# A change to a kernel

A Trainium2 kernel in raw Bass. Each change is traced through the code before it is run; then its result is given, and at the end why.

## The inputs

The reference program's inputs, by name, type and shape:

~~~text
x: float32 [4, 512, 512]
fside_BxSxS_0: float32 [4, 512, 512]
cond_512: float32 [4, 128]
L0_cond_w: float32 [512]
L0_cond_u: float32 [512]
L0_ffn_router_weight: float32 [64, 512]
L0_ffn_router_bias: float32 [64]
L0_ffn_expert_bias: float32 [64, 512]
L1_cond_w: float32 [512]
L1_cond_u: float32 [512]
L1_ffn_lut: float32 [16]
L1_ffn_gate_idx: int32 [1376, 512]
L1_ffn_up_idx: int32 [1376, 512]
L1_ffn_down_idx: int32 [512, 1376]
~~~

## The kernel

This version passes the check below. Parts that the changes do not touch are left out, as marked.

~~~python
from contextlib import ExitStack
import concourse.bass as bass
from concourse import mybir
F32 = mybir.dt.float32
F32R = mybir.dt.float32r
I32 = mybir.dt.int32
I16 = mybir.dt.int16
U8 = mybir.dt.uint8
ALU = mybir.AluOpType
ACT = mybir.ActivationFunctionType
P = 128
B, T, C = 4, 512, 512
CC = C // P
E = 64
TT = T // P
F = 1376
FJ = -(-F // P)
FLAST = F - (FJ - 1) * P
WJ = 3 * CC * P
SB = CC * P
NS = FJ * WJ // SB
HU = 2 * CC
KMAX = 30.0
EXP_KMAX = 1.0686474581524463e13
DEN_MIN = 1e-8
BIT0 = 0x20
TAKEN = -3.0e38
def build(nc, x, k, cond, w, u, router_w, router_b, expert_b, lut, idx, y):
    ctx = ExitStack()
    with ctx:
        def sb(name, shape, dt=F32, into=ctx):
            return into.enter_context(nc.sbuf_tensor(name, shape, dt))
        def ps(name):
            return ctx.enter_context(nc.psum_tensor(name, [P, T], F32))
        def sem(name):
            return ctx.enter_context(nc.semaphore(name))
        x1_dram = nc.dram_tensor("x1_scratch", (B, CC, P, T), F32, kind="Internal").ap()
        xh = sb("xh", [P, CC, T], F32R)
        xl = sb("xl", [P, CC, T], F32R)
        base1 = sb("base1", [P, CC, T])
        act_h = [sb(f"act_h{p}", [P, T]) for p in range(2)]
        hh = [sb(f"hh{p}", [P, T], F32R) for p in range(2)]
        hl = [sb(f"hl{p}", [P, T], F32R) for p in range(2)]
        rw = sb("rw", [P, CC, E])
        rb = sb("rb", [P, E])
# ... lines 46 to 72 left out
        lut_diff = sem("lut_diff")
        round_done = sem("round_done")
        go = sem("go")
        held = {n: sem(f"held_{n}") for n in ("act", "dve", "pool", "pe", "sp")}
        idx_in = [sem("idx_in0"), sem("idx_in1")]
        idx_narrow = sem("idx_narrow")
        bits03_ready = sem("bits03_ready")
        bits12_ready = sem("bits12_ready")
        leaves_act = sem("leaves_act")
        leaves_pool = sem("leaves_pool")
        pairs_done = sem("pairs_done")
        fours_done = sem("fours_done")
        weight_full = sem("weight_full")
        weight_hi = sem("weight_hi")
        weight_lo = sem("weight_lo")
        y_out = sem("y_out")
        names = """k_ahead k_in0 k_in1 x_in0 x_in1 x_in2 x_in3 xb_in0 xb_in1 x1_out0 x1_out1 x1_back cur_ready k_capped ek_ready ekv_ready
            e_ready e_capped t0_ready den_scans den_part num_scans num_half den_sum num_sum den_ready lifted num_full ln_done
            recip_done newton quotient ratio_done base0_ready logits_done l0_chain top_done exps_done picked picked_t
            pick_done spread_done mix_done mix_half mixed x1_ready t1_ready base1_ready x_hi x_lo gate_done up_done
            silu_done h_full h_hi h_lo down_done bank_done down_used""".split()
        S = {n: sem(n) for n in names}
        nums = sorted(s.num for s in S.values())
        assert nums == list(range(nums[0], nums[0] + len(nums)))
        cleared = range(nums[0], nums[-1] + 1)
        def hold(eng, name, s, value):
            eng.wait_ge(s, value)
            eng.sem_inc(held[name], 1)
        def begin_round(eng, name, n):
            if not isinstance(n, int) or n > 0:
                hold(eng, name, go, n)
        def end_round(eng):
            eng.drain().then_inc(round_done, 1)
        def next_round(sp):
            sp.wait_ge(round_done, 4)
            sp.sem_clear(cleared)
            sp.sem_clear(round_done)
            sp.sem_inc(go, 1)
        k_first = [[sem(f"k_first{r}{c}") for c in range(CC)] for r in range(2)]
        x1_first = [sem(f"x1_first{c}") for c in range(CC)]
        x_first = [[sem(f"x_first{r}{c}") for c in range(CC)] for r in range(2)]
        v = dict(locals())
        block_first(nc, v)
        v["wh"] = sb("wh", [P, FJ, WJ], F32R)
        v["wl"] = sb("wl", [P, FJ, WJ], F32R)
        block_lookup(nc, v)
        block_rounds(nc, v, [("loop", 2, B - 2), (B, B - 1, None)])
def row(a, b, c):
    return a.rearrange("b c p t -> (b c p) t")[bass.ds((b * CC + c) * P, P), :]
class Products:
    def __init__(self, nc, v):
        self.nc, self.S = nc, v["S"]
        self.v = v
    def exact(self, out, terms):
        ops = [(a, m) for (ah, al, mh, ml) in terms for (a, m) in ((ah, mh), (al, mh), (ah, ml))]
        for n, (a, m) in enumerate(ops):
            ins = self.nc.tensor.matmul(out, a, m, start=n == 0, stop=n == len(ops) - 1)
        return ins
    def into_hidden(self, j, off, out):
        wh, wl, xh, xl = (self.v[n] for n in ("wh", "wl", "xh", "xl"))
        return self.exact(out, [(wh[:, j, off + c * P:off + (c + 1) * P], wl[:, j, off + c * P:off + (c + 1) * P],
                                 xh[:, c, :], xl[:, c, :]) for c in range(CC)])
    def gate(self, pe, j):
        if j >= 1:
            pe.wait_ge(self.S["silu_done"], j)
        self.into_hidden(j, 0, self.v["ps_g"][:, :]).then_inc(self.S["gate_done"], 1)
    def up(self, pe, j):
        if j >= 1:
            pe.wait_ge(self.S["h_full"], j)
        self.into_hidden(j, CC * P, self.v["ps_u"][:, :]).then_inc(self.S["up_done"], 1)
    def down(self, pe, j):
        wh, wl, hh, hl, ps_d = (self.v[n] for n in ("wh", "wl", "hh", "hl", "ps_d"))
        pe.wait_ge(self.S["h_lo"], j + 1)
        K = P if j < FJ - 1 else FLAST
        for c in range(CC):
            s = slice((2 * CC + c) * P, (2 * CC + c + 1) * P)
            for n, (a, m) in enumerate(((wh, hh), (wl, hh), (wh, hl))):
                ins = self.nc.tensor.matmul(ps_d[c][:, :], a[0:K, j, s], m[j % 2][0:K, :],
                                            start=(j == 0 and n == 0), stop=(j == FJ - 1 and n == 2))
            if j == FJ - 1:
                ins.then_inc(self.S["bank_done"], 1)
        if j < FJ - 1:
            ins.then_inc(self.S["down_done"], 1)
    def silu(self, wait, j, q, reused):
        wait(self.S["gate_done"], j + 1)
        if reused:
            wait(self.S["h_lo"], j - 1)
        self.nc.scalar.activation(self.v["act_h"][q][:, :], self.v["ps_g"][:, :],
                                  ACT.Silu).then_inc(self.S["silu_done"], 1)
    def hidden(self, wait, j, q):
        wait(self.S["silu_done"], j + 1)
        wait(self.S["up_done"], j + 1)
        h = self.v["act_h"][q][:, :]
        self.nc.vector.tensor_tensor(h, h, self.v["ps_u"][:, :], ALU.mult).then_inc(self.S["h_full"], 1)
    def split_hi(self, wait, j, q, reused):
        wait(self.S["h_full"], j + 1)
        if reused:
            wait(self.S["down_done"], j - 1)
        self.nc.scalar.activation(self.v["hh"][q][:, :], self.v["act_h"][q][:, :],
                                  ACT.Copy).then_inc(self.S["h_hi"], 1)
    def split_lo(self, wait, j, q):
        wait(self.S["h_hi"], j + 1)
        self.nc.gpsimd.tensor_tensor(self.v["hl"][q][:, :], self.v["act_h"][q][:, :],
                                     self.v["hh"][q][:, :].bitcast(F32), ALU.subtract).then_inc(self.S["h_lo"], 1)
    def fetch_x1(self, sp, b, x1b):
        for c in range(CC):
            sp.dma_start(x1b[c][:, :], row(self.v["x1_dram"], b, c)).then_inc(self.S["x1_back"], 16)
    def store_y(self, sp, b, x1b):
        for c in range(CC):
            sp.wait_ge(self.S["down_used"], c + 1)
            sp.dma_start(row(self.v["y"], b, c), x1b[c][:, :]).then_inc(self.v["y_out"], 16)
    def add_x1(self, dve, x1b):
        dve.wait_ge(self.S["x1_back"], 16 * CC)
        for c in range(CC):
            dve.wait_ge(self.S["bank_done"], c + 1)
            self.nc.vector.tensor_tensor(x1b[c][:, :], x1b[c][:, :], self.v["ps_d"][c][:, :],
                                         ALU.add).then_inc(self.S["down_used"], 1)
    def input_hi(self, act, after_products, fresh):
        if after_products:
            act.wait_ge(self.S["up_done"], FJ)
        for c in range(CC):
            if fresh:
                act.wait_ge(self.S["base1_ready"], c + 1)
            self.nc.scalar.activation(self.v["xh"][:, c, :], self.v["base1"][:, c, :],
                                      ACT.Copy).then_inc(self.S["x_hi"], 1)
    def input_lo(self, eng, of, chunks):
        for c in chunks:
            eng.wait_ge(self.S["x_hi"], c + 1)
            of.tensor_tensor(self.v["xl"][:, c, :], self.v["base1"][:, c, :], self.v["xh"][:, c, :].bitcast(F32),
                             ALU.subtract).then_inc(self.S["x_lo"], 1)
def block_first(nc, v):
    sb, S, begin_round, end_round, next_round = (v[n] for n in "sb S begin_round end_round next_round".split())
    (x, k, x1_dram, rw, rb, eb, ones, ident, u_in, dec, osc2, base1, xh, xl) = (
        v[n] for n in "x k x1_dram rw rb eb ones ident u_in dec osc2 base1 xh xl".split())
    ps_a, ps_b, k_first, x_first = (v[n] for n in "ps_a ps_b k_first x_first".split())
    ps_den, ps_num, ps_mix = [v["ps_g"], v["ps_u"]], v["ps_d"][0:2], v["ps_d"][2:4]
    R2 = 2
    U = R2 * HU
    NQ = 4
    def unit(u):
        r, i = divmod(u, HU)
        return r, i, i % CC, i // CC
    def chunk_at(u):
        if u < U and unit(u)[3] == 0:
            return unit(u)[0], unit(u)[2]
    HALVED = [u for u in range(U) if unit(u)[3] == 1 or unit(u)[0] >= 1]
    MIXED = {1: (0,), 2: (1,), 3: (2,), 4: (3,)}
    BASE1 = {5: (0, 1), 6: (2, 3)}
    HIGH = {6: (0, 1), 7: (2, 3)}
    LOW = {7: (0,), 8: (1,), 9: (2,), 10: (3,)}
    def tail(table, u, behind=0):
        return [(r, c) for r in range(R2) for c in table.get(u - HU * (r + 1) + 1 - behind, ())]
    with ExitStack() as tmp:
        def t(name, shape, dt=F32):
            return sb(f"{name}_first", shape, dt, tmp)
# ... lines 228 to 234 left out
        eu, ev, fd, bd, fn, bn, den, rec, dr, quo = ([t(f"{n}{q}", [P, T]) for q in range(NQ)] for n in
                                                     "eu ev fd bd fn bn den rec dr quo".split())
        logits, marked, exps, picked = (t(n, [P, TT, E]) for n in "logits marked exps picked".split())
        picked_t = t("picked_t", [E, T])
        top8 = t("top8", [P, TT, 8])
# ... lines 240 to 242 left out
        block = tmp.enter_context(nc.Block())
        def gate_base1(S, eng, of, r, c):
            eng.wait_ge(S["t1_ready"], r * CC + c + 1)
            eng.wait_ge(S["ratio_done"], (r + 1) * HU)
            of.tensor_tensor(base1_of[r][:, c, :], base0[r][:, c, :], base1_of[r][:, c, :],
                             ALU.mult).then_inc(S["base1_ready"], 1)
        @block.sync
        def _(sp):
            def load(a, dst, sems, r, c):
                sp.dma_start(dst[r][c][:, :], row(a, r, c)).then_inc(sems[r][c], 16)
# ... lines 253 to 272 left out
        def _(act):
            def ek_of(r, c):
                act.wait_ge(S["k_capped"], r * CC + c + 1)
                nc.scalar.activation(ek[c][:, :], ek[c][:, :], ACT.Exp).then_inc(S["ek_ready"], 1)
            def eu_of(u):
                r, i, c, layer = unit(u)
                act.wait_ge(k_first[r][c], 16)
                if u >= NQ:
                    act.wait_ge(S["den_sum"], u - NQ + 1)
                    act.wait_ge(S["lifted"], u - NQ + 1)
                n = layer * CC + c
                nc.scalar.activation(eu[u % NQ][:, :], kb[r][c][:, :], ACT.Exp,
                                     bias=u_in[:, n:n + 1]).then_inc(S["e_ready"], 1)
            def sigmoid_x(r):
                for c in range(CC):
                    act.wait_ge(x_first[r][c], 16)
                    nc.scalar.activation(base0[r][:, c, :], xb[r][c][:, :], ACT.Sigmoid).then_inc(S["t0_ready"], 1)
            def sigmoid_x1(r, c):
                act.wait_ge(S["x1_ready"], r * CC + c + 1)
                nc.scalar.activation(base0[r][:, c, :], x1s[c][:, :], ACT.Sigmoid).then_inc(S["t1_ready"], 1)
# ... lines 293 to 338 left out
            end_round(act)
        @block.gpsimd
        def _(pool):
            def refine(u):
                q = u % NQ
                pool.wait_ge(S["recip_done"], u + 1)
                if u >= NQ:
                    pool.wait_ge(S["ratio_done"], u - NQ + 1)
                nc.gpsimd.tensor_tensor(dr[q][:, :], den[q][:, :], rec[q][:, :], ALU.mult).then_inc(S["newton"], 1)
            def weigh(r, c):
                pool.wait_ge(k_first[r][c], 16)
                pool.wait_ge(S["ek_ready"], r * CC + c + 1)
                if r >= 1:
                    pool.wait_ge(S["num_scans"], 2 * (HU * (r - 1) + CC + c + 1))
                nc.gpsimd.tensor_tensor(ekv[c][:, :], ek[c][:, :], kb[r][c][:, :], ALU.mult).then_inc(S["ekv_ready"], 1)
            def gate_base0(u):
                r, i, c, layer = unit(u)
                if layer == 0:
                    pool.wait_ge(S["ratio_done"], u + 1)
                    pool.wait_ge(S["t0_ready"], r * CC + c + 1)
                    nc.gpsimd.tensor_tensor(base0[r][:, c, :], base0[r][:, c, :], quo[u % NQ][:, :],
                                            ALU.mult).then_inc(S["base0_ready"], 1)
            def lower(u):
                for r1, c1 in tail(LOW, u):
                    if r1 == 0:
                        pool.wait_ge(S["x_hi"], c1 + 1)
                        nc.gpsimd.tensor_tensor(xl[:, c1, :], base1_of[0][:, c1, :], xh[:, c1, :].bitcast(F32),
                                                ALU.subtract).then_inc(S["x_lo"], 1)
            constants_pool(nc, v, pool)
            weigh(0, 0)
            for u in range(U):
# ... lines 370 to 374 left out
                if u >= NQ:
                    pool.wait_ge(S["num_sum"], u - NQ + 1)
                nc.gpsimd.tensor_tensor(ev[q][:, :], eu[q][:, :], kb[r][c][:, :], ALU.mult).then_inc(S["lifted"], 1)
                if u in HALVED:
                    pool.wait_ge(S["num_scans"], 2 * (u + 1))
                    nc.gpsimd.tensor_tensor(fn[q][:, 0:T - 1], fn[q][:, 0:T - 1], bn[q][:, 0:T - 1],
                                            ALU.add).then_inc(S["num_half"], 1)
                if chunk_at(u + 1):
# ... lines 383 to 389 left out
            for c1 in range(CC):
                gate_base1(S, pool, nc.gpsimd, R2 - 1, c1)
            end_round(pool)
        @block.tensor
        def _(pe):
            def add(out, m, n, first, last):
                return nc.tensor.matmul(out[:, 0:n], ident[:, :], m[:, 0:n], start=first, stop=last)
            def total_den(u):
                q, out = u % NQ, ps_den[u % 2]
                pe.wait_ge(S["den_scans"], 2 * u + 2)
                if u >= 2:
                    pe.wait_ge(S["den_ready"], u - 1)
                add(out, fd[q], T, True, False)
                add(out, bd[q], T - 1, False, False)
                pe.wait_ge(S["e_capped"], u + 1)
                add(out, eu[q], T, False, True).then_inc(S["den_sum"], 1)
            def total_num(u):
                r, i, c, layer = unit(u)
                q, out = u % NQ, ps_num[u % 2]
                if u in HALVED:
                    pe.wait_ge(S["num_half"], HALVED.index(u) + 1)
                else:
                    pe.wait_ge(S["num_scans"], 2 * u + 2)
                if u >= 2:
# ... lines 414 to 419 left out
            def mix(r, c):
                n = r * CC + c
                if c == 0:
                    pe.wait_ge(S["picked_t"], r + 1)
                    nc.tensor.matmul(ps_a[:, :], ones[0:E, :], picked_t[:, :], start=True,
                                     stop=True).then_inc(S["spread_done"], 1)
                if n >= 2:
                    pe.wait_ge(S["x1_ready"], n - 1)
                add(ps_mix[c % 2], xb[r][c], T, True, False)
                nc.tensor.matmul(ps_mix[c % 2][:, :], eb[:, c * P:(c + 1) * P], picked_t[:, :], start=False,
                                 stop=True).then_inc(S["mix_done"], 1)
# ... lines 431 to 453 left out
            end_round(pe)
        @block.vector
        def _(dve):
            V = nc.vector
            def cap(r, c):
                dve.wait_ge(k_first[r][c], 16)
                if r >= 1:
                    dve.wait_ge(S["den_scans"], 2 * (HU * (r - 1) + CC + c + 1))
                    dve.wait_ge(S["ekv_ready"], CC * (r - 1) + c + 1)
                V.tensor_scalar(ek[c][:, :], kb[r][c][:, :], KMAX, None, ALU.min).then_inc(S["k_capped"], 1)
            def scan_pair(src, fwd, bwd, d, done):
                V.tensor_tensor_scan(fwd[:, :], d.to_broadcast([P, T]), src[:, :], 0.0, ALU.mult,
                                     ALU.add).then_inc(done, 1)
                V.tensor_tensor_scan(bwd[:, T - 2::-1], src[:, T - 1:0:-1], d.to_broadcast([P, T - 1]), 0.0, ALU.add,
                                     ALU.mult).then_inc(done, 1)
            def guard(u):
                dve.wait_ge(S["den_sum"], u + 1)
                if u >= NQ:
                    dve.wait_ge(S["newton"], u - NQ + 1)
                V.tensor_scalar(den[u % NQ][:, :], ps_den[u % 2][:, :], DEN_MIN, None,
                                ALU.max).then_inc(S["den_ready"], 1)
            def finish(u):
# ... lines 476 to 485 left out
                dst = (quo[q][:, :], base1_of[r][:, c, :])[layer]
                V.scalar_tensor_tensor(out=dst, in0=dr[q][:, :], scalar=2.0, in1=quo[q][:, :], op0=ALU.subtract,
                                       op1=ALU.mult).then_inc(S["ratio_done"], 1)
            def mixture(r, c):
                n = r * CC + c
                dve.wait_ge(S["spread_done"], r + 1)
                V.tensor_tensor(base0[r][:, c, :], base0[r][:, c, :], ps_a[:, :], ALU.mult).then_inc(S["mix_half"], 1)
                dve.wait_ge(S["mix_half"], n + 1)
                dve.wait_ge(S["mix_done"], n + 1)
                if r >= 1:
                    dve.wait_ge(v["x1_first"][c], 16 * r)
                V.tensor_tensor(x1s[c][:, :], base0[r][:, c, :], ps_mix[c % 2][:, :], ALU.add).then_inc(S["x1_ready"], 1)
            chain = [0]
            def link(ins):
                chain[0] += 1
                ins.then_inc(S["l0_chain"], 1)
            def linked():
                dve.wait_ge(S["l0_chain"], chain[0])
# ... lines 504 to 517 left out
            def weigh_top():
                dve.wait_ge(S["exps_done"], r + 1)
                link(V.reciprocal(zinv[:, :], zsum[:, :]))
                linked()
                link(V.tensor_tensor(picked[:, :, :], marked[:, :, :], exps[:, :, :], ALU.mult))
                linked()
                V.tensor_tensor(picked[:, :, :], picked[:, :, :], zinv[:, :, None].to_broadcast([P, TT, E]),
                                ALU.mult).then_inc(S["picked"], 1)
# ... lines 526 to 564 left out
def take_bits03(V, v, p):
    V.tensor_scalar(v["bits03"][p][:, :], v["idx16"][p][:, :], 5, 0x100 + BIT0, ALU.logical_shift_left,
                    ALU.bitwise_and).then_inc(v["bits03_ready"], 1)
def narrow_idx(nc, v, p):
    nc.scalar.activation(v["idx16"][p][:, :], v["idx_sb"][p][:, :], ACT.Copy).then_inc(v["idx_narrow"], 1)
def block_lookup(nc, v):
    sb = v["sb"]
    (idx, wh, wl, lut_in, lut_d, hold) = (v[n] for n in "idx wh wl lut_in lut_d hold".split())
    (idx_in, idx_narrow, bits03_ready, bits12_ready, leaves_act, leaves_pool, pairs_done, fours_done, weight_full,
     weight_hi, weight_lo) = (v[n] for n in ("idx_in idx_narrow bits03_ready bits12_ready leaves_act leaves_pool "
                                             "pairs_done fours_done weight_full weight_hi weight_lo").split())
    begin_round, end_round, next_round = v["begin_round"], v["end_round"], v["next_round"]
    prod = Products(nc, v)
    ROUND = 1
    ACT_LEAVES = ((2, 4, 1, 0), (2, 4, 1, 0), (2, 4, 6, 1, 0))
    POOL_LEAVES = ((3, 5, 6, 7), (3, 5, 6, 7), (3, 5, 7))
    with ExitStack() as tmp:
# ... lines 582 to 586 left out
        def leaf(p, n):
            return odd[n // 2] if n % 2 else even[p][n // 2]
        def bit(p, n):
            pair = (bits12 if n in (1, 2) else bits03)[p][:, :].bitcast(U8).rearrange("p (n two) -> p n two", two=2)
            return pair[:, :, n // 2]
        wh_flat = wh[:, :, :].rearrange("p j n -> p (j n)")
# ... lines 593 to 595 left out
        def chunks(eng, step):
            def chunk(j, q):
                for part in range(3):
                    step(3 * j + part, (3 * q + part) % 2, j, q, part)
            for j in range(3):
                chunk(j, j % 2)
            with eng.Fori(0, (FJ - 3) // 2) as it:
                for jj in range(2):
                    chunk(2 * it + (3 + jj), 1 - jj)
        def at_least(j, n):
            return not isinstance(j, int) or j >= n
        @block.sync
        def _(sp):
            begin_round(sp, "sp", ROUND)
            def step(s, p, j, q, part):
                if isinstance(s, int) and s == 6:
                    prod.fetch_x1(sp, 0, x1b)
                    load_k_ahead(v, sp, 2)
                sp.wait_ge(idx_narrow, s + 1)
                sp.dma_start(idx_sb[p][:, :], idx_flat[bass.ds((s + 2) * P, P), :]).then_inc(idx_in[p], 16)
# ... lines 616 to 620 left out
            next_round(sp)
        def leaves(wait, of, s, p, which, done, each):
            wait(bits03_ready, s + 1)
            for n in which:
                sm, count = ((pairs_done, 4 * s - 4 + (n + 1) // 2) if n % 2 else
                             (weight_full, s - 1) if n else (weight_lo, s - 1))
                if not isinstance(count, int) or (count > 0 and s > 0):
                    wait(sm, count)
                args = (leaf(p, n)[:, :], bit(p, 0))
                if of is nc.scalar:
                    ins = of.activation(*args, ACT.Identity, bias=lut_in[:, 2 * n:2 * n + 1],
                                        scale=lut_d[:, n:n + 1])
                else:
                    ins = of.tensor_scalar(*args, lut_d[:, n:n + 1], lut_in[:, 2 * n:2 * n + 1], ALU.mult, ALU.add)
                if each or n == which[-1]:
                    ins.then_inc(done, 1)
        @block.scalar
        def _(act):
            def wait(sm, val):
                hold(act, "act", sm, val)
            def narrow(s, p):
                wait(idx_in[p], 8 * (s - p) + 16)
                narrow_idx(nc, v, p)
            begin_round(act, "act", ROUND)
            leaves(wait, nc.scalar, 0, 0, ACT_LEAVES[0], leaves_act, False)
            def step(s, p, j, q, part):
                leaves(wait, nc.scalar, s + 1, 1 - p, ACT_LEAVES[(part + 1) % 3], leaves_act, False)
                if isinstance(s, int) and s == 2:
                    nc.scalar.preload_act_table_set("silu_and_others")
                if part == 2:
                    prod.silu(wait, j, q, at_least(j, 2))
                if part == 0 and at_least(j, 1):
                    prod.split_hi(wait, j - 1, 1 - q, at_least(j, 3))
                wait(bits12_ready, s + 1)
                narrow(s + 2, p)
                wait(weight_full, s + 1)
                nc.scalar.activation(wh_flat[:, bass.ds(s * SB, SB)], leaf(p, 0)[:, :],
                                     ACT.Copy).then_inc(weight_hi, 1)
            chunks(act, step)
            prod.split_hi(wait, FJ - 1, (FJ - 1) % 2, True)
            prod.input_hi(act, True, fresh=False)
            end_round(act)
        @block.gpsimd
        def _(pool):
            def wait(sm, val):
                hold(pool, "pool", sm, val)
            begin_round(pool, "pool", ROUND)
            leaves(wait, nc.gpsimd, 0, 0, POOL_LEAVES[0], leaves_pool, True)
            def step(s, p, j, q, part):
                leaves(wait, nc.gpsimd, s + 1, 1 - p, POOL_LEAVES[(part + 1) % 3], leaves_pool, True)
                if part == 1 and at_least(j, 1):
                    prod.split_lo(wait, j - 1, 1 - q)
                wait(weight_hi, s + 1)
                nc.gpsimd.tensor_tensor(wl_flat[:, bass.ds(s * SB, SB)], leaf(p, 0)[:, :],
                                        wh_flat[:, bass.ds(s * SB, SB)].bitcast(F32), ALU.subtract).then_inc(weight_lo, 1)
            chunks(pool, step)
            prod.split_lo(wait, FJ - 1, (FJ - 1) % 2)
            prod.input_lo(pool, nc.gpsimd, (0, 2))
            end_round(pool)
        @block.tensor
        def _(pe):
            begin_round(pe, "pe", ROUND)
            for j in range(FJ):
                pe.wait_ge(weight_lo, 3 * j + 1)
                prod.gate(pe, j)
                pe.wait_ge(weight_lo, 3 * j + 2)
                prod.up(pe, j)
                if j >= 1:
                    prod.down(pe, j - 1)
            pe.wait_ge(weight_lo, 3 * FJ)
            prod.down(pe, FJ - 1)
            end_round(pe)
        @block.vector
        def _(dve):
            V = nc.vector
            def wait(sm, val):
                hold(dve, "dve", sm, val)
            def select(p, a, n):
                return V.copy_predicated(leaf(p, a)[:, :], bit(p, n), leaf(p, a + (1 << (n - 1)))[:, :])
            def take_bits12(s, p):
                V.tensor_scalar(bits12[p][:, :], idx16[p][:, :], 6, 0x180, ALU.logical_shift_left,
                                ALU.bitwise_and).then_inc(bits12_ready, 1)
            begin_round(dve, "dve", ROUND)
            take_bits12(0, 0)
            def step(s, p, j, q, part):
                wait(bits12_ready, s + 1)
                wait(leaves_act, s + 1)
                select(p, 0, 1).then_inc(pairs_done, 1)
                wait(idx_narrow, s + 2)
                if at_least(s, 1):
                    wait(weight_full, s)
                take_bits03(V, v, 1 - p)
                of_pool = [sum(map(len, POOL_LEAVES[:m])) for m in range(4)]
                for a in (2, 4, 6):
                    wait(leaves_pool, j * of_pool[3] + of_pool[part] + POOL_LEAVES[part].index(a + 1) + 1)
                    select(p, a, 1).then_inc(pairs_done, 1)
                wait(pairs_done, 4 * s + 2)
                select(p, 0, 2).then_inc(fours_done, 1)
                if part == 0 and at_least(j, 1):
                    prod.hidden(wait, j - 1, 1 - q)
                wait(pairs_done, 4 * s + 4)
                select(p, 4, 2).then_inc(fours_done, 1)
                take_bits12(s + 1, 1 - p)
                wait(fours_done, 2 * s + 2)
                select(p, 0, 3).then_inc(weight_full, 1)
            chunks(dve, step)
            prod.hidden(wait, FJ - 1, (FJ - 1) % 2)
            prod.input_lo(dve, V, (1, 3))
            prod.add_x1(dve, x1b)
            end_round(dve)
def block_rounds(nc, v, rounds):
    sb, S, hold = v["sb"], v["S"], v["hold"]
    begin_round, end_round, next_round = v["begin_round"], v["end_round"], v["next_round"]
    (x, k, x1_dram, rw, rb, eb, ones, ident, u_in, dec, osc, base1) = (
        v[n] for n in "x k x1_dram rw rb eb ones ident u_in dec osc base1".split())
    ps_a, ps_b, y_out = v["ps_a"], v["ps_b"], v["y_out"]
    prod = Products(nc, v)
    with ExitStack() as tmp:
        def t(name, shape, dt=F32):
            return sb(f"{name}_rounds", shape, dt, tmp)
        dec_cur, osc_cur, kb = v["dec_cur"], v["osc_cur"], v["kb"]
        base0 = t("base0", [P, CC, T])
        ek = [t(f"ek{p}", [P, T]) for p in range(2)]
        ekv = [t(f"ekv{p}", [P, T]) for p in range(2)]
        eu = [t(f"eu{p}", [P, T]) for p in range(2)]
        fd = [t(f"fd{p}", [P, T]) for p in range(2)]
        bd = [t(f"bd{p}", [P, T]) for p in range(2)]
        fn = [t(f"fn{p}", [P, T]) for p in range(2)]
# ... lines 749 to 761 left out
        def run(eng, body):
            for number, g, r in rounds:
                if number == "loop":
                    first, count = g, r
                    with eng.Fori(0, count) as it:
                        body(it + first, it + (first - 1), it + first)
                else:
                    body(number, g, r)
        @block.sync
        def _(sp):
            def store_x1(r, c):
                sp.wait_ge(S["x1_ready"], c + 1)
                sp.dma_start(row(x1_dram, r, c), xs[c % 2][:, :]).then_inc(S[f"x1_out{c % 2}"], 16)
# ... lines 775 to 785 left out
                        sp.dma_start(kb[c % 2][:, :], row(k, r, c)).then_inc(S[f"k_in{c % 2}"], 16)
                    sp.wait_ge(S["ratio_done"], HU)
                    prod.fetch_x1(sp, g, x1b)
                    load_k_ahead(v, sp, r + 1)
                    for c in range(CC):
                        if c >= 2:
                            sp.wait_ge(S[f"x1_out{c % 2}"], 16)
                            sp.wait_ge(S["t1_ready"], c - 1)
                            sp.dma_start(xs[c % 2][:, :], row(x, r, c)).then_inc(S[f"xb_in{c % 2}"], 16)
                        if c >= 1:
                            store_x1(r, c - 1)
                    store_x1(r, CC - 1)
                if r is None:
                    prod.fetch_x1(sp, g, x1b)
                prod.store_y(sp, g, x1b)
                if r is not None:
                    sp.wait_ge(S["k_ahead"], 32)
                    sp.wait_ge(S["x1_out0"], 32)
                    sp.wait_ge(S["x1_out1"], 32)
                next_round(sp)
            sp.wait_ge(y_out, 16 * CC)
            run(sp, body)
            sp.wait_ge(y_out, 16 * B * CC)
        @block.scalar
        def _(act):
            def ek_of(c):
                act.wait_ge(S["k_capped"], c + 1)
                nc.scalar.activation(ek[c % 2][:, :], ek[c % 2][:, :], ACT.Exp).then_inc(S["ek_ready"], 1)
            def eu_of(i):
                c, layer = divmod(i, 2)
                if layer == 0 and c >= 2:
                    act.wait_ge(S[f"k_in{c % 2}"], 16)
                if i >= 2:
                    act.wait_ge(S["num_full"], i - 1)
                n = layer * CC + c
                nc.scalar.activation(eu[i % 2][:, :], kb[c % 2][:, :], ACT.Exp,
                                     bias=u_in[:, n:n + 1]).then_inc(S["e_ready"], 1)
            def tanh_x(c):
                act.wait_ge(S[f"x_in{c}"], 16)
                nc.scalar.activation(base0[:, c, :], base0[:, c, :], ACT.Tanh, scale=0.5).then_inc(S["t0_ready"], 1)
            def body(number, g, r):
                G, R = g is not None, r is not None
                begin_round(act, "act", number)
                if R:
# ... lines 830 to 832 left out
                    eu_of(1)
                for j in range(FJ + 1):
                    rec = R and j < HU
                    if G and j >= 1:
# ... lines 837 to 847 left out
                    if R and j == 9:
                        act.wait_ge(S["pick_done"], 1)
                        nc.scalar.activation(picked_t, ps_b[0:E, :], ACT.Copy).then_inc(S["picked_t"], 1)
                    if G and j < FJ:
                        prod.silu(act.wait_ge, j, j % 2, j >= 2)
                    if G and R and j < CC:
# ... lines 854 to 870 left out
            run(act, body)
        @block.gpsimd
        def _(pool):
            def refine(i):
                pool.wait_ge(S["recip_done"], i + 1)
                nc.gpsimd.tensor_tensor(bd[i % 2][:, :], bd[i % 2][:, :], fd[i % 2][:, :],
                                        ALU.mult).then_inc(S["newton"], 1)
            def weigh(c):
                pool.wait_ge(S["ek_ready"], c + 1)
                if c >= 2:
                    pool.wait_ge(S["num_scans"], 4 * (c - 1))
                nc.gpsimd.tensor_tensor(ekv[c % 2][:, :], ek[c % 2][:, :], kb[c % 2][:, :],
                                        ALU.mult).then_inc(S["ekv_ready"], 1)
            def body(number, g, r):
                G, R = g is not None, r is not None
                begin_round(pool, "pool", number)
                if R:
                    weigh(0)
                for j in range(FJ + 1):
                    c, layer = divmod(j, 2)
                    q = j % 2
                    rec = R and j < HU
                    if G and j >= 1:
                        prod.split_lo(pool.wait_ge, j - 1, (j - 1) % 2)
                    if rec:
                        pool.wait_ge(S["den_part"], j + 1)
                        nc.gpsimd.tensor_tensor(fd[q][:, 0:T - 1], fd[q][:, 0:T - 1], bd[q][:, 0:T - 1],
                                                ALU.add).then_inc(S["den_sum"], 1)
                    if R and 1 <= j <= HU:
                        refine(j - 1)
                    if rec:
                        pool.wait_ge(S["num_scans"], 2 * (j + 1))
                        nc.gpsimd.tensor_tensor(fn[q][:, 0:T - 1], fn[q][:, 0:T - 1], bn[q][:, 0:T - 1],
                                                ALU.add).then_inc(S["num_sum"], 1)
                        pool.wait_ge(S["num_sum"], j + 1)
                        pool.wait_ge(S["lifted"], j + 1)
                        nc.gpsimd.tensor_tensor(fn[q][:, :], fn[q][:, :], eu[q][:, :],
                                                ALU.add).then_inc(S["num_full"], 1)
                        if layer == 1 and c + 1 < CC:
                            weigh(c + 1)
                    if R and j in (9, 10, 11):
                        for c1 in {9: (0, 1), 10: (2, 3), 11: ()}[j]:
                            pool.wait_ge(S["mixed"], c1 + 1)
                            pool.wait_ge(S[f"xb_in{c1 % 2}"], 16 * (c1 // 2 + 1))
                            nc.gpsimd.tensor_tensor(xs[c1 % 2][:, :], base0[:, c1, :], xs[c1 % 2][:, :],
                                                    ALU.add).then_inc(S["x1_ready"], 1)
                if R:
                    prod.input_lo(pool, nc.gpsimd, (0, 2))
                end_round(pool)
            run(pool, body)
        @block.tensor
        def _(pe):
            def mix(c):
                if c == 0:
                    pe.wait_ge(S["picked_t"], 1)
                else:
                    pe.wait_ge(S["mixed"], c)
                nc.tensor.matmul(ps_b[:, :], eb[:, c * P:(c + 1) * P], picked_t, start=True,
                                 stop=True).then_inc(S["mix_done"], 1)
            def body(number, g, r):
                G, R = g is not None, r is not None
                begin_round(pe, "pe", number)
                for j in range(FJ):
                    if R and j == 9:
                        pe.wait_ge(S["picked_t"], 1)
# ... lines 936 to 962 left out
                if G:
                    prod.down(pe, FJ - 1)
                end_round(pe)
            run(pe, body)
        @block.vector
        def _(dve):
            V = nc.vector
            def cap(c):
                if c >= 2:
                    dve.wait_ge(S[f"k_in{c % 2}"], 16)
                    dve.wait_ge(S["ekv_ready"], c - 1)
                V.tensor_scalar(ek[c % 2][:, :], kb[c % 2][:, :], KMAX, None, ALU.min).then_inc(S["k_capped"], 1)
            def scan_pair(src, fwd, bwd, d, done):
                V.tensor_tensor_scan(fwd[:, :], d.to_broadcast([P, T]), src[:, :], 0.0, ALU.mult,
                                     ALU.add).then_inc(done, 1)
                V.tensor_tensor_scan(bwd[:, T - 2::-1], src[:, T - 1:0:-1], d.to_broadcast([P, T - 1]), 0.0, ALU.add,
                                     ALU.mult).then_inc(done, 1)
            def finish(i):
                c, layer = divmod(i, 2)
                q = i % 2
                dve.wait_ge(S["num_full"], i + 1)
                dve.wait_ge(S["recip_done"], i + 1)
                V.scalar_tensor_tensor(out=fn[q][:, :], in0=fn[q][:, :], scalar=osc_cur[:, 0:1], in1=fd[q][:, :],
                                       op0=ALU.mult, op1=ALU.mult).then_inc(S["quotient"], 1)
                dve.wait_ge(S["quotient"], i + 1)
                dve.wait_ge(S["newton"], i + 1)
                dst = (fn[q][:, :], base1[:, c, :])[layer]
                V.scalar_tensor_tensor(out=dst, in0=bd[q][:, :], scalar=2.0, in1=fn[q][:, :], op0=ALU.subtract,
                                       op1=ALU.mult).then_inc(S["ratio_done"], 1)
                if layer == 0:
                    dve.wait_ge(S["ratio_done"], i + 1)
                    dve.wait_ge(S["t0_ready"], c + 1)
                    V.scalar_tensor_tensor(out=base0[:, c, :], in0=base0[:, c, :], scalar=1.0, in1=dst, op0=ALU.add,
                                           op1=ALU.mult).then_inc(S["base0_ready"], 1)
            def recurrence(j, G, g):
                c, layer = divmod(j, 2)
                q = j % 2
                d = dec_cur[:, layer * CC + c:layer * CC + c + 1]
                if G and j == 1:
                    hold(dve, "dve", y_out, 16 * CC * g)
                if j >= 2:
                    dve.wait_ge(S["ratio_done"], j - 1)
                    dve.wait_ge(S["base0_ready"], (j - 1 + 1) // 2)
                dve.wait_ge(S["ek_ready"], c + 1)
                scan_pair(ek[c % 2], fd[q], bd[q], d, S["den_scans"])
                dve.wait_ge(S["den_scans"], 2 * j + 2)
                dve.wait_ge(S["e_ready"], j + 1)
                V.scalar_tensor_tensor(out=fd[q][:, :], in0=eu[q][:, :], scalar=EXP_KMAX, in1=fd[q][:, :],
                                       op0=ALU.min, op1=ALU.add).then_inc(S["den_part"], 1)
                V.scalar_tensor_tensor(out=eu[q][:, :], in0=eu[q][:, :], scalar=EXP_KMAX, in1=kb[c % 2][:, :],
                                       op0=ALU.min, op1=ALU.mult).then_inc(S["lifted"], 1)
                dve.wait_ge(S["ekv_ready"], c + 1)
                scan_pair(ekv[c % 2], fn[q], bn[q], d, S["num_scans"])
                if j >= 1:
                    finish(j - 1)
                dve.wait_ge(S["den_sum"], j + 1)
                V.tensor_scalar(bd[q][:, :], fd[q][:, :], DEN_MIN, None, ALU.max).then_inc(S["den_ready"], 1)
                if layer == 0 and c + 1 < CC:
                    cap(c + 1)
            def body(number, g, r):
                G, R = g is not None, r is not None
                begin_round(dve, "dve", number)
                if R:
                    V.tensor_copy(dec_cur[:, :], dec[:, bass.ds(r, 1), :].rearrange("p b n -> p (b n)")
                                  ).then_inc(S["cur_ready"], 1)
                    V.tensor_copy(osc_cur[:, :], osc[:, bass.ds(r, 1)]).then_inc(S["cur_ready"], 1)
                    cap(0)
                    dve.wait_ge(S["cur_ready"], 2)
                for j in range(FJ + 1):
                    if G and j >= 1:
                        prod.hidden(dve.wait_ge, j - 1, (j - 1) % 2)
                    if R and j < HU:
                        recurrence(j, G, g)
                    if R and j == HU:
                        finish(HU - 1)
                        top_k()
                    if R and j in (9, 10, 11):
                        for c1 in {9: (0, 1), 10: (2, 3), 11: ()}[j]:
                            mixture(c1)
                        for c1 in {9: (), 10: (0, 1), 11: (2, 3)}[j]:
                            dve.wait_ge(S["t1_ready"], c1 + 1)
                            V.scalar_tensor_tensor(out=base1[:, c1, :], in0=base0[:, c1, :], scalar=1.0,
                                                   in1=base1[:, c1, :], op0=ALU.add,
                                                   op1=ALU.mult).then_inc(S["base1_ready"], 1)
                if R:
                    prod.input_lo(dve, V, (1, 3))
                if G:
                    prod.add_x1(dve, x1b)
                end_round(dve)
            def top_k():
                chain = [0]
                def link(ins):
                    chain[0] += 1
                    ins.then_inc(S["l0_chain"], 1)
                def linked():
                    dve.wait_ge(S["l0_chain"], chain[0])
# ... lines 1059 to 1065 left out
                linked()
                V.tensor_scalar(neg_max[:, :], top8[:, :, 0], -1.0, None, ALU.mult).then_inc(S["top_done"], 1)
                for n in range(TT):
                    link(V.match_replace(marked[:, n, :], top8[:, n, :], logits[:, n, :], TAKEN))
                linked()
                link(V.tensor_tensor(marked, marked, logits, ALU.not_equal))
                dve.wait_ge(S["exps_done"], 1)
                link(V.reciprocal(zinv[:, :], zsum[:, :]))
                linked()
                link(V.tensor_tensor(picked, marked, exps, ALU.mult))
                linked()
                V.tensor_tensor(picked, picked, zinv[:, :, None].to_broadcast([P, TT, E]),
                                ALU.mult).then_inc(S["picked"], 1)
            def mixture(c):
                if c == 0:
                    dve.wait_ge(S["spread_done"], 1)
                V.tensor_tensor(base0[:, c, :], base0[:, c, :], ps_a[:, :], ALU.mult).then_inc(S["mix_half"], 1)
                dve.wait_ge(S["mix_half"], c + 1)
                dve.wait_ge(S["mix_done"], c + 1)
                V.tensor_tensor(base0[:, c, :], base0[:, c, :], ps_b[:, :], ALU.add).then_inc(S["mixed"], 1)
            hold(dve, "dve", y_out, 16 * CC)
            run(dve, body)
def load_k_ahead(v, sp, r):
    for c in range(2):
        sp.dma_start(v["kb"][c][:, :], row(v["k"], r, c)).then_inc(v["S"]["k_ahead"], 16)
def load_constants(nc, v, sp, late):
    small = {"cond": v["cond_t"], "w": v["w_in"], "u": v["u_in"]}
    big = {"lut": v["lut_in"], "router_b": v["rb"], "expert_b": v["eb"], "router_w": v["rw"]}
    for n, dst in (big if late else small).items():
        src = v[n]
        if n in ("lut", "router_b"):
            src = src.to_broadcast([P, src.shape[1]])
        if n == "router_w":
            sp.dma_start(dst[:, :, :], src).then_inc(v["late_consts_in"], 16)
        elif late:
            sp.dma_start(dst[:, :], src).then_inc(v["late_consts_in"], 16)
        else:
            sp.dma_start(dst[:, :], src).then_inc(v["consts_in"], 16)
def constants_act(nc, v, act):
    tf, dec0, ps_a, w_in, setup_exp = (v[n] for n in "tf dec0 ps_a w_in setup_exp".split())
    nc.scalar.preload_act_table_set("natural_log_exp_and_others")
    act.wait_ge(v["consts_in"], 48)
    act.wait_ge(v["cond_sum"], 1)
    nc.scalar.activation(tf[:, 0, :], ps_a[:, 0:B], ACT.Exp, scale=-1.0).then_inc(setup_exp, 1)
    nc.scalar.activation(dec0[:, 0, :], w_in[:, :], ACT.Exp).then_inc(setup_exp, 1)
    act.wait_ge(setup_exp, 2)
    nc.scalar.activation(dec0[:, 1, :], dec0[:, 0, :], ACT.Exp, scale=-1.0).then_inc(setup_exp, 1)
def constants_pool(nc, v, pool):
    ones, ident, pool_consts = (v[n] for n in "ones ident pool_consts".split())
    nc.gpsimd.memset(ones[:, :], 1.0).then_inc(pool_consts, 1)
    nc.gpsimd.memset(ident[:, :], 0.0).then_inc(pool_consts, 1)
    pool.wait_ge(pool_consts, 2)
    nc.gpsimd.affine_select(out=ident[:, :], in_=ident[:, :], compare_op=ALU.not_equal, fill=1.0, base=0,
                            pattern=[[-1, P]], channel_multiplier=1).then_inc(pool_consts, 1)
def constants_pe(nc, v, pe):
    pe.wait_ge(v["consts_in"], 48)
    pe.wait_ge(v["pool_consts"], 3)
    nc.tensor.matmul(v["ps_a"][:, 0:B], v["ones"][:, :], v["cond_t"][:, :], start=True,
                     stop=True).then_inc(v["cond_sum"], 1)
def constants_dve(nc, v, dve, late):
    tf, dec, dec0, osc, osc2, setup_dve = (v[n] for n in "tf dec dec0 osc osc2 setup_dve".split())
    EARLY = 4
    def done(ins, wait=None):
        ins.then_inc(setup_dve, 1)
        if wait:
            dve.wait_ge(setup_dve, wait)
    def decay(b):
        return nc.vector.tensor_scalar(dec[:, b, :], dec0[:, 1, :], tf[:, 3, b:b + 1], None, ALU.mult)
    if not late:
        dve.wait_ge(v["setup_exp"], 3)
        done(nc.vector.tensor_scalar(tf[:, 1, :], tf[:, 0, :], 1.0, None, ALU.add), 1)
        done(nc.vector.reciprocal(tf[:, 2, :], tf[:, 1, :]), 2)
        done(nc.vector.tensor_scalar(tf[:, 3, :], tf[:, 2, :], 0.5, 0.5, ALU.mult, ALU.add), 3)
        done(decay(0), EARLY)
    else:
        done(nc.vector.tensor_scalar(osc2[:, :], tf[:, 2, :], -0.2, -0.8, ALU.mult, ALU.add))
        done(nc.vector.tensor_scalar(osc[:, :], tf[:, 2, :], -0.1, -0.4, ALU.mult, ALU.add))
        for b in range(1, B):
            done(decay(b), EARLY + 1 + B if b == B - 1 else None)
def constants_lut(nc, v, dve):
    lut_d, lut_in, lut_diff = v["lut_d"], v["lut_in"], v["lut_diff"]
    dve.wait_ge(v["late_consts_in"], 64)
    pair = lut_in[:, :].rearrange("p (n two) -> p n two", two=2)
    nc.vector.tensor_tensor(lut_d[:, :], pair[:, :, 1], pair[:, :, 0], ALU.subtract).then_inc(lut_diff, 1)
    dve.wait_ge(lut_diff, 1)
    nc.vector.tensor_scalar(lut_d[:, :], lut_d[:, :], 1.0 / BIT0, None, ALU.mult)
def kernel(**inputs):
    import numpy as np
# ... lines 1154 to 1156 left out
    def columns(v):
        return v.reshape(CC, P).T
    def chunked(idx):
        idx = np.pad(idx, ((0, FJ * P - F), (0, 0)))
        return idx.reshape(FJ, P, CC, P).transpose(0, 3, 2, 1).reshape(FJ, P, CC * P)
    down = np.pad(a["L1_ffn_down_idx"], ((0, 0), (0, FJ * P - F))).T.reshape(FJ, P, C)
    idx = np.concatenate([chunked(a["L1_ffn_gate_idx"]), chunked(a["L1_ffn_up_idx"]), down], axis=2)
    idx = idx.reshape(FJ, P, WJ // SB, SB).transpose(0, 2, 1, 3).reshape(NS, P, SB)
    idx = np.pad(idx, ((0, 2), (0, 0), (0, 0)))
    arrays = {
# ... lines 1167 to 1179 left out
    aps = {n: nc.dram_tensor(f"in_{n}", v.shape, mybir.dt.from_np(v.dtype), kind="ExternalInput").ap()
           for n, v in arrays.items()}
    y = nc.dram_tensor("y", (B, CC, P, T), F32, kind="ExternalOutput").ap()
# ... lines 1183 to 1187 left out
~~~

## The check

Each version is built for the chip and then run in the instruction-level simulator with its race detector on. The run must end, and the outputs must be finite and agree with the reference within bounds. A version can fail by a data race, a semaphore race, a deadlock, NaN or inf, wrong values, a read of memory that it has not written, or a refusal by the build. The simulator fills memory that was never written with NaN and refuses most reads of bytes that still belong to an earlier tile.

## Change 1, to the kernel above

~~~diff
--- before.py
+++ after.py
@@ -170,9 +170,9 @@
             wait(self.S["down_done"], j - 1)
         self.nc.scalar.activation(self.v["hh"][q][:, :], self.v["act_h"][q][:, :],
                                   ACT.Copy).then_inc(self.S["h_hi"], 1)
-    def split_lo(self, wait, j, q):
+    def split_lo(self, wait, j, q, of):
         wait(self.S["h_hi"], j + 1)
-        self.nc.gpsimd.tensor_tensor(self.v["hl"][q][:, :], self.v["act_h"][q][:, :],
+        of.tensor_tensor(self.v["hl"][q][:, :], self.v["act_h"][q][:, :],
                                      self.v["hh"][q][:, :].bitcast(F32), ALU.subtract).then_inc(self.S["h_lo"], 1)
     def fetch_x1(self, sp, b, x1b):
         for c in range(CC):
@@ -669,12 +669,11 @@
             def step(s, p, j, q, part):
                 leaves(wait, nc.gpsimd, s + 1, 1 - p, POOL_LEAVES[(part + 1) % 3], leaves_pool, True)
                 if part == 1 and at_least(j, 1):
-                    prod.split_lo(wait, j - 1, 1 - q)
+                    prod.split_lo(wait, j - 1, 1 - q, nc.gpsimd)
                 wait(weight_hi, s + 1)
                 nc.gpsimd.tensor_tensor(wl_flat[:, bass.ds(s * SB, SB)], leaf(p, 0)[:, :],
                                         wh_flat[:, bass.ds(s * SB, SB)].bitcast(F32), ALU.subtract).then_inc(weight_lo, 1)
             chunks(pool, step)
-            prod.split_lo(wait, FJ - 1, (FJ - 1) % 2)
             prod.input_lo(pool, nc.gpsimd, (0, 2))
             end_round(pool)
         @block.tensor
@@ -725,6 +724,7 @@
                 select(p, 0, 3).then_inc(weight_full, 1)
             chunks(dve, step)
             prod.hidden(wait, FJ - 1, (FJ - 1) % 2)
+            prod.split_lo(wait, FJ - 1, (FJ - 1) % 2, V)
             prod.input_lo(dve, V, (1, 3))
             prod.add_x1(dve, x1b)
             end_round(dve)
@@ -803,7 +803,6 @@
                     sp.wait_ge(S["x1_out0"], 32)
                     sp.wait_ge(S["x1_out1"], 32)
                 next_round(sp)
-            sp.wait_ge(y_out, 16 * CC)
             run(sp, body)
             sp.wait_ge(y_out, 16 * B * CC)
         @block.scalar
@@ -890,8 +889,8 @@
                     c, layer = divmod(j, 2)
                     q = j % 2
                     rec = R and j < HU
-                    if G and j >= 1:
-                        prod.split_lo(pool.wait_ge, j - 1, (j - 1) % 2)
+                    if G and 1 <= j < FJ:
+                        prod.split_lo(pool.wait_ge, j - 1, (j - 1) % 2, nc.gpsimd)
                     if rec:
                         pool.wait_ge(S["den_part"], j + 1)
                         nc.gpsimd.tensor_tensor(fd[q][:, 0:T - 1], fd[q][:, 0:T - 1], bd[q][:, 0:T - 1],
@@ -998,8 +997,6 @@
                 c, layer = divmod(j, 2)
                 q = j % 2
                 d = dec_cur[:, layer * CC + c:layer * CC + c + 1]
-                if G and j == 1:
-                    hold(dve, "dve", y_out, 16 * CC * g)
                 if j >= 2:
                     dve.wait_ge(S["ratio_done"], j - 1)
                     dve.wait_ge(S["base0_ready"], (j - 1 + 1) // 2)
@@ -1011,6 +1008,8 @@
                                        op0=ALU.min, op1=ALU.add).then_inc(S["den_part"], 1)
                 V.scalar_tensor_tensor(out=eu[q][:, :], in0=eu[q][:, :], scalar=EXP_KMAX, in1=kb[c % 2][:, :],
                                        op0=ALU.min, op1=ALU.mult).then_inc(S["lifted"], 1)
+                if j == 0:
+                    hold(dve, "dve", y_out, 16 * CC * g)
                 dve.wait_ge(S["ekv_ready"], c + 1)
                 scan_pair(ekv[c % 2], fn[q], bn[q], d, S["num_scans"])
                 if j >= 1:
@@ -1031,6 +1030,8 @@
                 for j in range(FJ + 1):
                     if G and j >= 1:
                         prod.hidden(dve.wait_ge, j - 1, (j - 1) % 2)
+                    if G and j == FJ:
+                        prod.split_lo(dve.wait_ge, j - 1, (j - 1) % 2, V)
                     if R and j < HU:
                         recurrence(j, G, g)
                     if R and j == HU:
@@ -1083,7 +1084,6 @@
                 dve.wait_ge(S["mix_half"], c + 1)
                 dve.wait_ge(S["mix_done"], c + 1)
                 V.tensor_tensor(base0[:, c, :], base0[:, c, :], ps_b[:, :], ALU.add).then_inc(S["mixed"], 1)
-            hold(dve, "dve", y_out, 16 * CC)
             run(dve, body)
 def load_k_ahead(v, sp, r):
     for c in range(2):
~~~

### Trace

1. The diff, hunk by hunk.
 - `split_lo` gains `of`. It still reads `act_h[q]` and `hh[q]`, writes `hl[q]` and increments `h_lo`.
 - Lookup, gpsimd: the call in `step` passes `nc.gpsimd`. The call for `FJ - 1` after `chunks` is removed.
 - Lookup, vector: `split_lo(..., FJ - 1, ..., V)` is added between `hidden` and `input_lo`.
 - Rounds, sync: `sp.wait_ge(y_out, 16 * CC)` before `run` is removed.
 - Rounds, gpsimd: `split_lo` now runs for `1 <= j < FJ`.
 - Rounds, vector, `recurrence`: the `y_out` hold at `j == 1` is removed and one at `j == 0` is added, after `lifted` and before the `ekv` scans.
 - Rounds, vector, `body`: at `j == FJ`, `split_lo` follows `hidden`.
 - Rounds, vector: the hold before `run` is removed.

2. Constants and operands. F = 1376 gives FJ = 11, so the moved split is j = 10 with q = 0. The operands are `hl[0]` (F32R), `act_h[0]` and `hh[0]` bitcast to F32, all in SBUF and all starting at partition 0, with ALU subtract. VectorE already runs this form in `input_lo` with `xl` and `xh`. No two-quadrant pair arises. The operands are legal.

3. Data hazards of the moved split. `hidden(10)` writes `act_h[0]` and increments `h_full` to 11. `split_hi(10)` waits for `h_full` 11 and `down_done` 9, writes `hh[0]` and increments `h_hi` to 11. The vector split waits for `h_hi` 11. The read of `act_h[0]` is therefore ordered through ScalarE. The earlier reader of `hl[0]` is `down(8)`, covered by `down_done` 9. The data side of this instruction closes.

4. Does the vector wait for `h_hi` 11 deadlock? ScalarE's `split_hi(10)` needs only `h_full` 11, from the preceding vector instruction, and `down_done` 9, from PE's `down(8)`, which needs `h_lo` 9 from the pool. No cycle appears in the printed lines.

5. `h_lo` now has two incrementing engines: the pool for j = 0..9 and VectorE for j = 10. PE's `down(9)` waits with `pe.wait_ge(self.S["h_lo"], j + 1)`, that is `h_lo >= 10`. Can the sum 10 be nine pool increments plus the vector one, with pool split 9 outstanding? That happens unless something orders pool split 9 before vector split 10.

6. The question in the lookup block. Pool split 9 is issued in the step with j = 10, part 1, s = 31, before the `wl_flat` subtraction that takes `weight_lo` to 32. PE waits `weight_lo, 3 * j + 2` = 32 before `up(10)`. `up_done` 11 then gates `hidden(10)`, `h_full` 11, `split_hi(10)`, `h_hi` 11 and the vector split. The Trainium skill's TensorE page calls GPSIMD strict FIFO per Q7 core, so each core finishes split 9 before its share of the `wl` subtraction. The increment to `weight_lo` 32 needs every core. The lookup block is closed by `pe.wait_ge(weight_lo, 3 * j + 2)`.

7. The same question in the rounds, in the last round (4, 3, None), where R is false. Pool j = 10 runs split 9 after `h_hi` 10; pool j = 11 runs none. VectorE at j = 11 runs `hidden(10)`, then split 10. Backwards from split 10:
 - `h_hi` 11 comes from `split_hi(10)`, which needs `h_full` 11 and `down_done` 9;
 - `down_done` 9 means `down(8)` finished, which needed `h_lo` 9;
 - `h_full` 11 needs `silu_done` 11 and `up_done` 11;
 - `silu(10)` needs `gate_done` 11 and `h_lo` 9;
 - `gate(10)` needs `silu_done` 10, and `up(10)` needs `h_full` 10.
 None of these asks for `h_lo` 10. No `weight_lo` chain exists here, because the weights are finished.

8. PE issue order is the one thing that could add the missing edge. If `down(9)` is issued before `up(10)`, its wait for 10 comes before `up_done` 11, and vector split 10 cannot have incremented yet. The body of PE's loop is partly left out, so this order is not visible. The lookup block issues gate, up, then `down(j - 1)`, and the rounds end with the same trailing `prod.down(pe, FJ - 1)`. Under that order, `up(10)` goes before the wait in `down(9)`, and the edge is missing.

9. The consequence under that order. Pool split 9 may lag while PE runs `gate(10)` and `up(10)`, ScalarE runs `silu(10)` and `split_hi(10)`, and VectorE increments `h_lo`. With nine pool increments that makes 10. `down(9)` then reads `hl[1]` while the pool may still be writing it. Even if timing makes the pool win, the wait for 10 can be met by different increments, and no printed line orders them.

10. The loop rounds (r = 2, 3). Pool split 9 precedes the pool's `x1_ready` increments for chunks 2 and 3 at j = 10. If ScalarE waits for those before `split_hi(10)`, the order is restored; those ScalarE lines are left out. The last round has no such path.

11. The `y_out` holds. The loop has g = 1, 2. `recurrence` always has R, and all rounds have G, so `j == 0` holds for 64 and then 128. In both rounds `ratio_done` HU follows the hold, and `fetch_x1` waits for it, so refetching `x1b` stays behind the earlier stores. The new hold also precedes every j = 1 write that the old one guarded.

12. The two removed waits before `run`. They kept round 2's first writes behind batch 0's stores out of the lookup `x1b`. Now `cap(0)` into `ek[0]`, the `fd[0]` and `bd[0]` scans, ScalarE's `eu` and any sync loads precede the hold, while `fn` and `bn` come after it. Whether the lookup `x1b` shares bytes with the early ones depends on allocations in left-out lines. This is a possible data race, neither shown nor closed.

13. Can a `y_out` wait be met by the wrong stores? Round g's stores need `down_used`, which VectorE increments after its hold, so 64 * g counts only earlier stores. That holds for g = 1, 2.

14. Weighing. The most supported fault is the split of `h_lo` between two engines: in the last round `h_lo >= 10` can be met by VectorE's increment for j = 10 in place of the pool's for j = 9. It rests on PE issuing `up(10)` before `down(9)`, as the lookup block does. The early round-2 writes over a lookup tile are second, resting on unseen addresses; that race would come earlier if the tiles overlap. The forecast is a semaphore race on `h_lo`.

Verdict before the run: it fails with a semaphore race (chance of passing: 34 in 100).

### Result

The version failed with a semaphore race.

~~~text
SemaphoreRace: DVE (I-5148) increments semaphore 182:h_lo from 10 to 11 and is not ordered after PE (I-4782)'s wait for it >= 10, which can be met by Pool (I-3903) (incremented it to 10) and also by this update: on hardware the wait may pass after either.
~~~

## Trying a fix

Step 9 found this: PE (I-4782) is the wait of `down(9)` for `h_lo` >= 10, Pool (I-3903) is split 9, DVE (I-5148) is split 10. The repair can order split 10 after Pool's tenth increment. A wait inside `split_lo` serves both vector calls.

~~~diff
--- before.py
+++ after.py
@@ -172,4 +172,6 @@
                                   ACT.Copy).then_inc(self.S["h_hi"], 1)
     def split_lo(self, wait, j, q, of):
+        if of is self.nc.vector:
+            wait(self.S["h_lo"], j)
         wait(self.S["h_hi"], j + 1)
         of.tensor_tensor(self.v["hl"][q][:, :], self.v["act_h"][q][:, :],
~~~

VectorE waits for `h_lo` >= 10, which only ten Pool increments can reach, so its increment follows every increment that `down(9)` counts. Pool split 9 depends on nothing VectorE does after the new wait, so no cycle appears. The remaining risk is the moved `y_out` hold: early round writes may overlap the lookup `x1b`. The fault shown is likely from the last round, later than such a race, so that risk weighs little. Chance of passing: 85 in 100.

The patched version passed the check.

The run confirms that the added `wait(self.S["h_lo"], j)` removes the reported race and that no other fault shows in the simulator; the patched version was not run on a chip. It cures the fault and keeps the moved split. It gives up any overlap of split 10 with Pool's split 9; in the lookup `weight_lo` 32 already ordered them. The forecast's last round and `x1b` overlap rest on left-out lines. No run tested the `y_out` hunks alone.

## Why change 1 failed

The deciding rule: an increment that a wait did not count is safe when ordered after the wait or after the increments that it counted. The message shows the case; the rule is settled from the tools' source. Before the change Pool alone incremented `h_lo`, in order, so a wait for 10 meant that split 9 had finished. A chip could let `down(9)` read `hl[1]` before Pool has written it (not run).

The trace in hindsight. Steps 5, 7 and 9 decided it, and they hold. Step 8 rested on left-out PE lines; the message, by finding VectorE's increment unordered after the wait for 10, supports the guessed order of `up(10)` before `down(9)`. Step 10 also rested on left-out ScalarE lines and stays open. Step 12's doubt, the removed `y_out` waits, remains in the patched version, which leaves them removed; the simulator met no race there, and a chip is not settled.

To carry over. When one increment of a counted semaphore moves to another engine, check each wait below the final count: unless the moved increment is ordered after it, or after the increments that it counts, it can fill in for a missing one.
